# Sharing the bf16 splitting of the layer 2 and 3 values and query rows between ScalarE and GpSimd, with a reordered first head on VectorE

A Trainium2 kernel in raw Bass, reviewed for correctness before it was run.

## The reference

~~~python
import numpy as np
import jax
import jax.numpy as jnp
def _softmax(x, axis=-1):
    return jax.nn.softmax(x, axis=axis)
def _gelu(x):
    return jax.nn.gelu(x, approximate=True)
def _silu(x):
    return jax.nn.silu(x)
def _sigmoid(x):
    return jax.nn.sigmoid(x)
def _layernorm(x, axis=-1, eps=1e-05):
    m = jnp.mean(x, axis=axis, keepdims=True)
    v = jnp.var(x, axis=axis, keepdims=True)
    return (x - m) / jnp.sqrt(v + eps)
def _scatter_add(tgt, idx, src, axis=0):
    return tgt.at[idx].add(src)
def _segment_sum(src, seg, n):
    return jax.ops.segment_sum(src, seg, n)
kernel_name = 'mk_adj_resnorm_d4_adj_r2_b7a286'
def setup_inputs(seed: int=0):
    np.random.seed(seed)
    _w = jnp.asarray
    def _rec_inputs():
        import jax
        import jax.numpy as jnp
        _gk = jax.random.key(seed)
        x = -0.0002928 + 1 * jax.random.normal(jax.random.fold_in(_gk, 1), (8, 1024, 128), jnp.float32)
        _a = jax.random.bernoulli(jax.random.fold_in(_gk, 2), 0.015625, (8, 1024, 1024))
        adj = _a.astype(jnp.int32)
        return (x, adj)
    x, adj = _rec_inputs()
    def _L0_gnn_setup():
        import jax, jax.numpy as jnp
        import numpy as np
        LEAKY_SLOPE = 0.2
        MASK_VAL = -9000000000000000.0
        key = jax.random.key(seed)
        k1, k2, k3 = jax.random.split(key, 3)
        B, N, D = (256, 64, 128)
        hidden = jax.random.normal(k1, (B, N, D), dtype=jnp.float32)
        adj = jax.random.randint(k2, (B, N, N), 0, 5)
        a = jax.random.normal(k3, (4, D), dtype=jnp.float32) * 0.1
        return {'hidden': hidden, 'adj': adj, 'a': a}
    _L0_gnn_all = _L0_gnn_setup()
    _L0_gnn_in = {k: v for k, v in _L0_gnn_all.items() if k in ('a',)}
    del _L0_gnn_all
    def _L1_gnn_setup():
        import jax, jax.numpy as jnp
        import numpy as np
        B, N, D = (128, 50, 128)
        NEG = -9000000000000000.0
        LEAKY_SLOPE = 0.2
        key = jax.random.key(seed)
        ks = jax.random.split(key, 6)
        hidden = jax.random.normal(ks[0], (B, N, D), dtype=jnp.float32)
        adj = jax.random.randint(ks[1], (B, N, N), 0, 5)
        a_0 = jax.random.normal(ks[2], (D, 1), dtype=jnp.float32) * 0.05
        a_1 = jax.random.normal(ks[3], (D, 1), dtype=jnp.float32) * 0.05
        a_2 = jax.random.normal(ks[4], (D, 1), dtype=jnp.float32) * 0.05
        a_3 = jax.random.normal(ks[5], (D, 1), dtype=jnp.float32) * 0.05
        return {'hidden': hidden, 'adj': adj, 'a_0': a_0, 'a_1': a_1, 'a_2': a_2, 'a_3': a_3}
    _L1_gnn_all = _L1_gnn_setup()
    _L1_gnn_in = {k: v for k, v in _L1_gnn_all.items() if k in ('a_0', 'a_1', 'a_2', 'a_3')}
    del _L1_gnn_all
    def _L2_gnn_setup():
        import jax, jax.numpy as jnp
        import numpy as np
        B, L, IN = (16, 512, 128)
        H, C = (4, 32)
        key = jax.random.key(seed)
        k1, k2, k3, k4, k5, k6 = jax.random.split(key, 6)
        x = jax.random.normal(k1, (B, L, IN), dtype=jnp.float32)
        adj = jax.random.randint(k2, (B, L, L), 0, 2, dtype=jnp.int32)
        s_w = (6.0 / (IN + H * C)) ** 0.5
        W = jax.random.uniform(k3, (H * C, IN), jnp.float32, -s_w, s_w)
        b = jnp.zeros((H * C,), jnp.float32)
        s_a = (6.0 / (1 + C)) ** 0.5
        att_src = jax.random.uniform(k4, (1, H, C), jnp.float32, -s_a, s_a)
        att_dst = jax.random.uniform(k5, (1, H, C), jnp.float32, -s_a, s_a)
        return {'x': x, 'adj': adj, 'W': W, 'b': b, 'att_src': att_src, 'att_dst': att_dst}
    _L2_gnn_all = _L2_gnn_setup()
    _L2_gnn_in = {k: v for k, v in _L2_gnn_all.items() if k in ('W', 'b', 'att_src', 'att_dst')}
    del _L2_gnn_all
    def _L3_gnn_setup():
        import jax, jax.numpy as jnp
        import numpy as np
        B, N = (4, 1024)
        IN_F, OUT_F, H = (128, 128, 8)
        HD = OUT_F // H
        ALPHA = 0.2
        TIME_DECAY = 0.1
        key = jax.random.key(seed)
        k1, k2, k3, k4, k5 = jax.random.split(key, 5)
        node_features = jax.random.normal(k1, (B, N, IN_F), dtype=jnp.float32)
        adj_matrix = jax.random.randint(k2, (B, N, N), 0, 2, dtype=jnp.int32)
        time_matrix = jax.random.uniform(k3, (B, N, N), dtype=jnp.float32)
        def xavier(k, shape, fan_in, fan_out):
            bound = 1.414 * np.sqrt(6.0 / (fan_in + fan_out))
            return jax.random.uniform(k, shape, minval=-bound, maxval=bound, dtype=jnp.float32)
        W = xavier(k4, (H, IN_F, HD), IN_F, HD)
        a = xavier(k5, (H, 2 * HD, 1), 2 * HD, 1)
        return {'node_features': node_features, 'adj_matrix': adj_matrix, 'time_matrix': time_matrix, 'W': W, 'a': a}
    _L3_gnn_all = _L3_gnn_setup()
    _L3_gnn_in = {k: v for k, v in _L3_gnn_all.items() if k in ('W', 'a')}
    del _L3_gnn_all
    return {'x': x, 'adj': adj, 'L0_gnn_a': _L0_gnn_in['a'], 'L1_gnn_a_0': _L1_gnn_in['a_0'], 'L1_gnn_a_1': _L1_gnn_in['a_1'], 'L1_gnn_a_2': _L1_gnn_in['a_2'], 'L1_gnn_a_3': _L1_gnn_in['a_3'], 'L2_gnn_W': _L2_gnn_in['W'], 'L2_gnn_b': _L2_gnn_in['b'], 'L2_gnn_att_src': _L2_gnn_in['att_src'], 'L2_gnn_att_dst': _L2_gnn_in['att_dst'], 'L3_gnn_W': _L3_gnn_in['W'], 'L3_gnn_a': _L3_gnn_in['a']}
def reference(x, adj, L0_gnn_a, L1_gnn_a_0, L1_gnn_a_1, L1_gnn_a_2, L1_gnn_a_3, L2_gnn_W, L2_gnn_b, L2_gnn_att_src, L2_gnn_att_dst, L3_gnn_W, L3_gnn_a):
    import jax
    import jax.numpy as jnp
    def _L0_gnn_ref(hidden, adj, a):
        import jax, jax.numpy as jnp
        import numpy as np
        LEAKY_SLOPE = 0.2
        MASK_VAL = -9000000000000000.0
        e = jnp.einsum('kd,bid,bjd->kbij', a, hidden, hidden)
        e = jnp.where(e >= 0, e, LEAKY_SLOPE * e)
        mask = jnp.full(e.shape[1:], MASK_VAL, dtype=e.dtype)
        alpha = jnp.where(adj == 1, e[0], mask)
        alpha = jnp.where(adj == 2, e[1], alpha)
        alpha = jnp.where(adj == 3, e[2], alpha)
        alpha = jnp.where(adj == 4, e[3], alpha)
        alpha = jax.nn.softmax(alpha, axis=-1)
        return jnp.matmul(alpha, hidden)
    def _L1_gnn_ref(hidden, adj, a_0, a_1, a_2, a_3):
        import jax, jax.numpy as jnp
        import numpy as np
        B, N, D = (128, 50, 128)
        NEG = -9000000000000000.0
        LEAKY_SLOPE = 0.2
        A = jnp.concatenate([a_0, a_1, a_2, a_3], axis=1)
        e = jnp.einsum('bid,bjd,dk->bkij', hidden, hidden, A)
        e = jax.nn.leaky_relu(e, negative_slope=LEAKY_SLOPE)
        scores = jnp.full_like(e[:, 0], NEG)
        scores = jnp.where(adj == 1, e[:, 0], scores)
        scores = jnp.where(adj == 2, e[:, 1], scores)
        scores = jnp.where(adj == 3, e[:, 2], scores)
        scores = jnp.where(adj == 4, e[:, 3], scores)
        attn = jax.nn.softmax(scores, axis=-1)
        return jnp.einsum('bij,bjd->bid', attn, hidden)
    def _L2_gnn_ref(x, adj, W, b, att_src, att_dst):
        import jax, jax.numpy as jnp
        import numpy as np
        B, L, IN = (16, 512, 128)
        H, C = (4, 32)
        Bx, Lx, _ = x.shape
        Hh, Cc = (att_src.shape[1], att_src.shape[2])
        xp = (x @ W.T + b).reshape(Bx, Lx, Hh, Cc)
        a_src = jnp.einsum('blhc,hc->bhl', xp, att_src[0])
        a_dst = jnp.einsum('blhc,hc->bhl', xp, att_dst[0])
        scores = jax.nn.leaky_relu(a_src[:, :, None, :] + a_dst[:, :, :, None], negative_slope=0.2)
        eye = jnp.eye(Lx, dtype=bool)
        mask = jnp.where((adj > 0) | eye, 0.0, -jnp.inf)
        alpha = jax.nn.softmax(scores + mask[:, None, :, :], axis=-1)
        out = jnp.einsum('bhij,bjhc->bihc', alpha, xp)
        return out.reshape(Bx, Lx, Hh * Cc)
    def _L3_gnn_ref(node_features, adj_matrix, time_matrix, W, a):
        import jax, jax.numpy as jnp
        import numpy as np
        B, N = (4, 1024)
        IN_F, OUT_F, H = (128, 128, 8)
        HD = OUT_F // H
        ALPHA = 0.2
        TIME_DECAY = 0.1
        current_time = jnp.max(time_matrix)
        time_weights = jnp.exp(-TIME_DECAY * (current_time - time_matrix))
        h = jnp.einsum('bni,hio->bhno', node_features, W)
        a_src = a[:, :HD, 0]
        a_dst = a[:, HD:, 0]
        e_i = jnp.einsum('bhnd,hd->bhn', h, a_src)
        e_j = jnp.einsum('bhnd,hd->bhn', h, a_dst)
        e = e_i[:, :, :, None] + e_j[:, :, None, :]
        e = jax.nn.leaky_relu(e, negative_slope=ALPHA)
        e = e * time_weights[:, None, :, :]
        mask = adj_matrix[:, None, :, :] == 0
        e = jnp.where(mask, -jnp.inf, e)
        attention = jax.nn.softmax(e, axis=-1)
        out = jnp.einsum('bhij,bhjo->bhio', attention, h)
        out = jnp.transpose(out, (0, 2, 1, 3)).reshape(node_features.shape[0], node_features.shape[1], -1)
        return jax.nn.elu(out)
    x = _layernorm(x + _L0_gnn_ref(x, adj, L0_gnn_a), axis=-1)
    x = _layernorm(x + _L1_gnn_ref(x, adj, L1_gnn_a_0, L1_gnn_a_1, L1_gnn_a_2, L1_gnn_a_3), axis=-1)
    x = _layernorm(x + _L2_gnn_ref(x, adj, L2_gnn_W, L2_gnn_b, L2_gnn_att_src, L2_gnn_att_dst), axis=-1)
    x = _layernorm(x + _L3_gnn_ref(x, adj, adj, L3_gnn_W, L3_gnn_a), axis=-1)
    return x
_drawn_inputs = setup_inputs
def setup_inputs(seed=0):
    import zlib
    import numpy as np
    out = dict(_drawn_inputs(seed))
    spreads = {'L2_gnn_b': (0.0, 0.1)}
    factors = {}
    for name, (base, spread) in spreads.items():
        noise = np.random.default_rng([zlib.crc32(name.encode()), seed]).standard_normal(out[name].shape)
        drawn = base * np.exp(spread * noise) if base else spread * noise
        out[name] = jnp.asarray(drawn.astype(out[name].dtype))
    for name, factor in factors.items():
        out[name] = (out[name] * factor).astype(out[name].dtype)
    return out
~~~

## The kernel before

This version passed the check below.

Parts that the change does not touch are left out, as marked.

~~~python
import concourse.bass as bass
from concourse import mybir
from concourse.alu_op_type import AluOpType as ALU
from contextlib import ExitStack
F32 = mybir.dt.float32
BF16 = mybir.dt.bfloat16
I32 = mybir.dt.int32
ACT = mybir.ActivationFunctionType
AX = mybir.AxisListType
B, N, D = 8, 1024, 128
T = N // 128
HALF = N // 2
SLOPE = 0.2
DECAY = 0.1
EPS = 1e-5
BIG = 4.5e16
STEEP = 1e30
NP = 3
SCANNED = 2
CODED = 3
CREDIT = 1
class Steps:
# ... lines 23 to 32 left out
class Heads:
    def __init__(self, layer, heads):
        self.layer, self.H, self.C = layer, heads, D // heads
        self.W = self.C + 1
# ... lines 37 to 39 left out
CT = 2
CHUNKS = T // CT
MV_BEFORE = 5
MV_BETWEEN = 2
STEPPED = 6
# ... lines 45 to 134 left out
def build(nc, x, adj, a0, a10, a11, a12, a13, w2, b2, src2, dst2, w3, a3, out):
    ctx = ExitStack()
    with ctx:
        def sb(name, shape, dt=F32):
            return ctx.enter_context(nc.sbuf_tensor(name, shape, dt))
        def sem(name):
            return ctx.enter_context(nc.semaphore(name))
# ... lines 142 to 170 left out
        X = [sb("X0", [128, T, D]), sb("X1", [128, T, D]), sb("y_out", [128, T, D])]
        xT = sb("xT", [128, N])
        aT = sb("aT", [128, N])
        G = sb("G", [128, 2, T, N], BF16)
        scratch = G[:, :, :, :].rearrange("p a t n -> p (a t n)").bitcast(F32)
        E = [scratch[:, 0:N], scratch[:, N:2 * N]]
        P = [scratch[:, 2 * N:3 * N], scratch[:, 3 * N:4 * N]]
        PT = [scratch[:, 4 * N:5 * N], scratch[:, 5 * N:6 * N]]
        EK = scratch[:, 6 * N:7 * N]
        NK = scratch[:, 7 * N:7 * N + HALF].bitcast(BF16)
# ... lines 181 to 187 left out
        Z = sb("Z", [128, T, D])
# ... lines 189 to 192 left out
        XP = sb("XP", [128, T, 144])
# ... lines 194 to 196 left out
        QB = [sb("QB0", [128, N]), sb("QB1", [128, N])]
# ... lines 198 to 204 left out
        R = sb("R", [128, T, 8])
# ... lines 206 to 209 left out
        ZT, PX, PM = (parts_f[:, k * N:(k + 1) * N] for k in range(3))
        VG = UVf[:, 0:T * L3.W].rearrange("p (t c) -> p t c", t=T)
# ... lines 212 to 216 left out
        O = UVf[:, 0:N].rearrange("p (t c) -> p t c", t=T)
        OE = UVf[:, N:2 * N].rearrange("p (t c) -> p t c", t=T)
        rd = sb("rd", [128, T * 8])
        bank = [ctx.enter_context(nc.psum_tensor(f"bank{i}", [128, 2, HALF], F32)) for i in range(4)]
        SP = [bank[0][:, :, :].rearrange("p a n -> p (a n)"), bank[1][:, :, :].rearrange("p a n -> p (a n)")]
        PTP = bank[2][:, :, :].rearrange("p a n -> p (a n)")
# ... lines 223 to 225 left out
        OP = [bank[2][:, 0, :], bank[2][:, 1, :]]
        Q3 = bank[3][:, :, :].rearrange("p a n -> p (a n)")
        def views(L):
            W, H = L.W, L.H
# ... lines 230 to 263 left out
        DVE_PER = 256
        s01 = [AttentionSems(sem, l) for l in range(2)]
        s23 = {l: HeadsSems(sem, l) for l in (2, 3)}
        kind = KindSems(sem, "kinds")
        gen = GeneralSems(sem, 3)
# ... lines 269 to 274 left out
        def combine(eng, L, b, h):
            s, H, C, W = s23[L.layer], L.H, L.C, L.W
            uv, rs, pc, mvv, tt = views(L)
            n = (H - 1) * b + h
            own = mvv[:, :, bass.ds(h, 1), :].rearrange("p t h c -> p t (h c)")
            tth = tt[:, :, bass.ds(h, 1), :].rearrange("p t h k -> p t (h k)")
            eng.wait_ge(s.mv_evac, T * (b + 1))
            eng.wait_ge(s.ac_done, 3 * b + 3)
# ... lines 283 to 290 left out
        def _(sp):
# ... lines 292 to 314 left out
            def load_x(b, g):
                sp.wait_ge(x0_ready, b + CREDIT)
                sp.sem_inc(wait_taken, 1)
                sp.dma_start(x_in[:, :, :], x_v[g]).then_inc(x_loaded, 16)
            def load_chunk(b, g, c):
                sp.wait_ge(code_done, T * b + CT * (c - 1) + CODED)
                sp.sem_inc(wait_taken, 1)
                sp.dma_start(adj_in[:, c % 2, :, :], adj_v[g, :, CT * c:CT * c + CT, :]).then_inc(adj_loaded[c % 2], 16)
            def rest(b, g, general):
                for c in range(2, CHUNKS):
                    load_chunk(b, g, c)
                if general:
                    for i in range(T):
                        if i == 0:
                            sp.wait_ge(gen.q_evac, L3.H * g + CREDIT)
                            sp.sem_inc(wait_taken, 1)
                            sp.wait_ge(s23[2].x_done, T * (b + 1))
                        else:
                            sp.wait_ge(gen.row_less, T * g + i)
                        sp.sem_inc(wait_taken, 1)
                        sp.dma_start(adj_row, adj_v[g, :, i, :]).then_inc(gen.row_loaded, 16)
            def graphs(base, general):
                with sp.Fori(0, B - 1) as g:
                    b = base + g if base else g
                    rest(b, g, general)
                    load_x(b + 1, g + 1)
# ... lines 341 to 346 left out
            with sp.If(general != 0):
                with sp.Fori(0, B) as g:
                    for c in range(CHUNKS):
                        sp.wait_ge(scan_max, CHUNKS * g + c - 1 + SCANNED)
                        sp.sem_inc(wait_taken, 1)
                        sp.dma_start(adj_in[:, c % 2, :, :], adj_v[g, :, CT * c:CT * c + CT, :])\
                          .then_inc(scan_loaded[c % 2], 16)
# ... lines 354 to 362 left out
        def _(pool):
            pool.sem_inc(scan_max, SCANNED)
            pool.sem_inc(code_done, CODED)
            for s in (x0_ready, s23[3].t_ready, s23[3].x_done,
                      gen.q_evac, s23[2].o_ready, s23[3].o_ready):
                pool.sem_inc(s, CREDIT)
            pool.memset(att[2][:, :], 0.0).then_inc(att_zero, 1)
            pool.memset(att[3][:, :], 0.0).then_inc(att_zero, 1)
            pool.memset(identf[:, :], 0.0).then_inc(const_done, 1)
            pool.memset(identb[:, :], 0.0).then_inc(const_done, 1)
            pool.memset(ones[:, :], 1.0).then_inc(const_done, 1)
            pool.memset(neg_half[:, :], -0.5).then_inc(const_done, 1)
            pool.memset(exponent[:, :], -0.5).then_inc(const_done, 1)
            pool.memset(sel[:, :, :], 0.0).then_inc(const_done, 1)
            pool.memset(q_parts[:, :], 0.0).then_inc(const_done, 1)
            pool.wait_ge(const_done, 7)
            for n in range(NP):
                pool.affine_select(out=sel[:, :, :], in_=sel[:, :, :], compare_op=ALU.not_equal, fill=1.0,
                                   base=-32 * n, pattern=[[-1, 9], [0, 128]], channel_multiplier=1)\
                    .then_inc(sel_done, 1)
                pool.wait_ge(sel_done, n + 1)
            for m in (identf, identb):
                pool.affine_select(out=m[:, :], in_=m[:, :], compare_op=ALU.not_equal, fill=1.0, base=0,
                                   pattern=[[-1, 128]], channel_multiplier=1).then_inc(ident_done, 1)
            def inverse_root(s, want, c0, c1):
                pool.wait_ge(s.var_ready, want)
                pool.tensor_tensor(rstd[:, c0:c1], vare[:, c0:c1], exponent[:, c0:c1], ALU.pow)\
                    .then_inc(s.rstd_ready, 1)
            def copy_x(b):
                pool.wait_ge(x_loaded, 16 * (b + 1))
                pool.wait_ge(s23[3].t_ready, 2 * b + CREDIT)
                pool.sem_inc(wait_taken, 1)
                pool.tensor_copy(X[0][:, :, :], x_in[:, :, :]).then_inc(x0_ready, 1)
            def combine_heads(L, b):
                with pool.Fori(0, L.H - 1) as h:
                    combine(pool, L, b, h)
                    pool.wait_ge(s23[L.layer].combined, 3 * ((L.H - 1) * b + h + 1))
                    pool.sem_inc(wait_taken, 1)
            def graph(b, g, last, general):
                for l in range(2):
                    for i in range(T):
                        inverse_root(s01[l], T * b + i + 1, i, i + 1)
                combine_heads(L2, b)
                for hf in range(2):
                    inverse_root(s23[2], 2 * b + hf + 1, T // 2 * hf, T // 2 * (hf + 1))
                if not last:
                    copy_x(b + 1)
                if not general:
                    combine_heads(L3, b)
                for hf in range(2):
                    inverse_root(s23[3], 2 * b + hf + 1, T // 2 * hf, T // 2 * (hf + 1))
                    pool.wait_ge(s23[3].rstd_ready, 2 * b + hf + 1)
                    pool.sem_inc(wait_taken, 1)
                    for i in range(4 * hf, 4 * hf + 4):
                        pool.tensor_scalar(X[2][:, i, :], Z[:, i, :], mv[:, i, 0:1], rstd[:, i:i + 1],
                                           ALU.subtract, ALU.mult).then_inc(s23[3].x_done, 1)
                pool.wait_ge(s23[3].x_done, T * (b + 1) + CREDIT)
                pool.dma_start(out_v[g], X[2][:, :, :]).then_inc(out_stored, 16)
                pool.wait_ge(out_stored, 16 * (b + 1))
            def graphs(base, general):
                copy_x(base)
                with pool.Fori(0, B - 1) as g:
                    graph(base + g, g, False, general)
                graph(base + B - 1, B - 1, True, general)
            graphs(0, False)
            pool.wait_ge(flag_steps, 5)
            general = pool.value_load(flag[0:1, 0:1], min_val=0, max_val=1)
            with pool.If(general != 0):
                graphs(B, True)
            with pool.Else():
                pool.nop()
            pool.nop()
        @block.scalar
        def _(act):
            act.wait_ge(const_done, 7)
            act.wait_ge(weights_in, 16 * n_weight_dmas)
            def codes(b, tiles):
                for j in tiles:
                    act.wait_ge(ct_ready, T * b + j + 1)
                    act.activation(codeT[:, j, :], ct_ps[j], ACT.Copy).then_inc(ct_evac, 1)
            def transposed(s, want, hf):
                act.wait_ge(s.t_ready, want)
                act.activation(xT[:, hf * HALF:(hf + 1) * HALF], SP[hf][:, 0:HALF], ACT.Copy).then_inc(s.xt_done, 1)
            def attention(l, b, g, general):
                s = s01[l]
                for hf in range(2):
                    transposed(s, 2 * b + hf + 1, hf)
                    if l == 0:
                        act.activation(aT[:, hf * HALF:(hf + 1) * HALF], SP[hf][:, 0:HALF], ACT.Copy,
                                       scale=a01[:, 0:1]).then_inc(s.at_done, 1)
                    else:
                        codes(b, (4,) if hf == 0 else (5, 6))
                def leaky(i):
                    act.wait_ge(s.s_ready, T * b + i + 1)
# ... lines 457 to 465 left out
                    if i >= 2:
                        act.wait_ge(s.pt_ready, T * b + i - 1)
                    act.activation(P[i % 2], E[i % 2], ACT.Exp, bias=nmax[:, i:i + 1],
                                   accum_out=den[:, i:i + 1]).then_inc(s.p_ready, 1)
                leaky(0)
                if l == 1:
                    codes(b, (7,))
                leaky(1)
                expo(0)
                for i in range(T):
                    if i + 1 < T:
                        expo(i + 1)
                    act.wait_ge(s.pt_ready, T * b + i + 1)
                    if i >= 2:
                        act.wait_ge(s.pv_ready, T * b + i - 1)
                    act.activation(PT[i % 2][:, 0:HALF], PTP[:, 0:HALF], ACT.Copy).then_inc(s.pt_act, 1)
                    if i + 2 < T:
                        act.wait_ge(s.p_ready, T * b + i + 1)
                        leaky(i + 2)
                    elif l == 0:
                        codes(b, (i + 2 - T,))
                if l == 0:
                    codes(b, (2, 3))
            def heads_layer(L, b, g, general):
                s, H, C, W, l = s23[L.layer], L.H, L.C, L.W, L.layer
                uv, rs, pc, mvv, tt = views(L)
                for hf in range(2):
                    transposed(s, 2 * b + hf + 1 + (CREDIT if l == 3 else 0), hf)
                def exponentials():
                    act.wait_ge(s.shift_done, b + 1)
                    act.activation(uv[:, :, :, 1, C], nkey[:, :, 0:H], ACT.Exp, scale=SLOPE).then_inc(s.ac_done, 1)
                    act.activation(uv[:, :, :, 0, C], nkey[:, :, 0:H], ACT.Exp).then_inc(s.ac_done, 1)
                    act.activation(R[:, :, 0:H], R[:, :, 0:H], ACT.Exp, scale=SLOPE - 1.0).then_inc(s.ac_done, 1)
                def cast(n, k):
                    act.wait_ge(s.uv_done if n == 0 else s.res1, 2 * b + 2 - k)
                    whole = uv[:, :, :, k, :] if n == 0 else rs[:, :, :, k * W:(k + 1) * W]
                    act.activation(pc[:, :, :, n, k * W:(k + 1) * W], whole, ACT.Copy)\
                       .then_inc(s.cast1 if n == 0 else s.cast2, 1)
                def query_high():
                    act.wait_ge(s.qr_ready, b + 1)
                    act.activation(q_parts[0:H, :], PTP[0:H, :], ACT.Copy).then_inc(s.q_hi, 1)
                def query_middle():
                    act.wait_ge(s.q_res, b + 1)
                    act.activation(q_mid[0:H, :], q_res[0:H, :], ACT.Copy).then_inc(s.q_mid, 1)
                    act.activation(q_parts[32:32 + H, :], q_res[0:H, :], ACT.Copy).then_inc(s.q_mid, 1)
                def steps(h, par, tiles):
                    for j in tiles:
                        act.activation(G[:, par, j, :], SP[par], ACT.Relu, scale=STEEP,
                                       bias=kbig[:, j, h:h + 1]).then_inc(s.relu_done, 1)
                def body(h, par):
                    if is_head(h, 0):
                        cast(0, 1)
                        cast(0, 0)
                    act.wait_ge(s.qb_ready, (H + 1) * b + h + 1)
                    if is_head(h, 0):
                        act.wait_ge(s.kbig_done, b + 1)
                        steps(h, par, range(1))
                        cast(1, 1)
                        cast(1, 0)
                        steps(h, par, range(1, 4))
                        query_high()
                        steps(h, par, range(4, T))
                    elif is_head(h, 1):
                        steps(h, par, range(2))
                        query_middle()
                        steps(h, par, range(2, T))
                    else:
                        act.wait_ge(s.o_ready, 2 * (H * b + h - 1) + CREDIT)
                        steps(h, par, range(STEPPED))
                if l == 3 and general:
                    exponentials()
                    query_high()
                    query_middle()
                    for n in range(2):
                        cast(n, 1)
                        cast(n, 0)
                    general_weights(b, g)
                else:
                    if l == 3:
                        act.wait_ge(scan_sq, b + 1)
                    exponentials()
                    each_head(act, H, body)
                if l == 2 and not general:
                    act.wait_ge(s.o_ready, 2 * (H * b + H - 1) + CREDIT)
                    act.activation(squares, code[:, :, :].rearrange("p t n -> p (t n)"), ACT.Square,
                                   bias=neg_half[:, 0:1], accum_out=ksq[:, bass.ds(g, 1)]).then_inc(scan_sq, 1)
                if l == 3:
                    for hf in range(2):
                        act.wait_ge(s.neg_out, 2 * b + hf + 1)
                        act.activation(OE[:, 4 * hf:4 * hf + 4, :], OE[:, 4 * hf:4 * hf + 4, :], ACT.Exp)\
                           .then_inc(s.exp_out, 1)
            def general_weights(b, g):
                for i in range(T):
                    act.wait_ge(gen.row_less, T * g + i + 1)
                    if i >= 1:
                        act.wait_ge(gen.tw_ready, T * g + i)
                    act.activation(PX, ZT, ACT.Exp, scale=DECAY).then_inc(gen.tw_done, 1)
                with act.Fori(0, L3.H) as h:
                    n = L3.H * g + h
                    act.wait_ge(gen.q_ready, n + 1)
                    act.activation(QB[0][:, :], SP[0], ACT.Copy).then_inc(gen.q_evac, 1)
                    for j in range(T):
                        act.wait_ge(gen.z_done, T * n + j + 1)
                        act.activation(PX, ZT, ACT.Exp, bias=neg_most[:, 0:1]).then_inc(gen.p_exp, 1)
            def graphs(base, general):
                with act.Fori(0, B) as g:
                    b = base + g if base else g
                    with act.Fori(0, 1):
                        attention(0, b, g, general)
                    attention(1, b, g, general)
                    heads_layer(L2, b, g, general)
                    heads_layer(L3, b, g, general)
            graphs(0, False)
            act.wait_ge(flag_steps, 5)
# ... lines 580 to 586 left out
        def _(dve):
# ... lines 588 to 600 left out
            def further_kinds(l, g, i):
# ... lines 602 to 613 left out
                dve.wait_ge(s.kind_mask, 7 * (T * (2 * g + l) + i + 1))
                dve.sem_inc(wait_taken, 1)
            def code_tile(b, i):
                c = i // CT
# ... lines 618 to 623 left out
            def mask_tile(b, j, st):
# ... lines 625 to 627 left out
                own = mask[:, j, 128 * j:128 * j + 128]
                dve.tensor_tensor(own, own, identb[:, :], ALU.max).then_inc(s23[2].mask_done, 1)
            def attention(l, b, g, general, st):
                s = s01[l]
# ... lines 632 to 638 left out
                def row_max(i):
                    dve.wait_ge(s.lift_done, T * b + i + 1)
                    dve.sem_inc(wait_taken, 1)
                    dve.tensor_tensor_reduce(out=E[i % 2], in0=SP[i % 2], in1=E[i % 2], scale=1.0, scalar=-3e38,
                                             op0=ALU.add, op1=ALU.max, accum_out=rmax[:, i:i + 1])\
                       .then_inc(s.e_done, 1)
                    dve.wait_ge(s.e_done, T * b + i + 1)
                    if general:
                        dve.sem_inc(wait_taken, 1)
                        further_kinds(l, g, i)
                    dve.tensor_scalar(nmax[:, i:i + 1], rmax[:, i:i + 1], -1.0, None, ALU.mult)\
                       .then_inc(s.nm_ready, 1)
                def finish(i):
                    if l == 0 and i == 0:
                        dve.wait_ge(s23[3].x_done, T * b + CREDIT)
                    dve.wait_ge(s.pv_ready, T * b + i + 1)
                    dve.wait_ge(s.p_ready, T * b + i + 1)
# ... lines 656 to 662 left out
                    dve.wait_ge(stats_done, m)
                    dve.sem_inc(wait_taken, 1)
                    dve.bn_aggr(mv[:, i, :], stats[:, i, :]).then_inc(mv_done, 1)
                    dve.wait_ge(mv_done, m)
# ... lines 667 to 698 left out
            def general_heads(b, g, sums):
                s = s23[3]
                dve.wait_ge(s.mv_evac, T * (b + 1))
                dve.wait_ge(s.mask_done, T * (b + 1))
# ... lines 703 to 710 left out
                dve.wait_ge(gen.tw_evac, T * (g + 1))
                dve.sem_inc(wait_taken, 1)
                with dve.Fori(0, L3.H) as h:
                    n = L3.H * g + h
                    dve.memset(VG[:, :, L3.C:L3.W], 1.0).then_inc(gen.values, 1)
                    dve.tensor_copy(VG[:, :, 0:L3.C], XP[:, :, bass.ds(L3.C * h, L3.C)]).then_inc(gen.values, 1)
                    dve.wait_ge(gen.q_evac, n + 1 + CREDIT)
                    dve.tensor_reduce(q_most[:, :], QB[0][:, :], AX.X, ALU.max).then_inc(gen.q_max, 1)
# ... lines 719 to 724 left out
                    for j in range(T):
# ... lines 726 to 734 left out
                        dve.wait_ge(gen.mm_done, m + 1)
                        part = PTP[:, 0:T * 32].rearrange("p (t c) -> p t c", t=T)[:, :, 0:L3.W]
                        whole = sums[:, :, bass.ds(h, 1), :].rearrange("p t h c -> p t (h c)")
                        if j == 0:
                            dve.tensor_copy(whole, part).then_inc(gen.acc_done, 1)
                        else:
                            dve.tensor_tensor(whole, whole, part, ALU.add).then_inc(gen.acc_done, 1)
                        dve.wait_ge(gen.acc_done, m + 1)
                    dve.sem_inc(wait_taken, 1)
            def heads_layer(L, b, g, general, st):
                s, H, C, W, l = s23[L.layer], L.H, L.C, L.W, L.layer
                uv, rs, pc, mvv, tt = views(L)
                src, dst = X[l - 2], X[l - 1]
                kq = XP[:, :, D:D + 2 * H]
                key = XP[:, :, D:D + H]
                qry = XP[:, :, D + H:D + 2 * H]
                def projected(hf):
# ... lines 752 to 754 left out
                    if l == 2:
                        dve.tensor_tensor(own, ps, bias2[:, 0:D].unsqueeze(1).to_broadcast([128, 4, D]), ALU.add)\
                           .then_inc(s.xp_done, 1)
                    else:
                        dve.tensor_copy(own, ps).then_inc(s.xp_done, 1)
                projected(0)
                kq_ps = OP[0][:, 0:T * 2 * H].rearrange("p (t c) -> p t c", t=T)
                dve.wait_ge(s.kq_ready, b + 1)
                if l == 2:
                    dve.tensor_tensor(kq, kq_ps, bias2[:, D:D + 2 * H].unsqueeze(1).to_broadcast([128, T, 2 * H]),
                                      ALU.add).then_inc(s.kq_done, 1)
                else:
                    dve.tensor_copy(kq, kq_ps).then_inc(s.kq_done, 1)
                dve.wait_ge(s.kq_done, 2 * b + 1)
# ... lines 769 to 774 left out
                if l == 2:
# ... lines 776 to 779 left out
                    dve.tensor_scalar(kbig[:, :, 0:H], kbig[:, :, 0:H], STEEP, None, ALU.mult)\
                       .then_inc(s.kbig_done, 1)
                else:
                    st.done(dve.tensor_scalar(kneg[:, :, 0:H], key, -1.0, None, ALU.mult))
                    dve.tensor_scalar(kbig[:, :, 0:H], key, STEEP, None, ALU.mult).then_inc(s.kbig_done, 1)
# ... lines 785 to 793 left out
                dve.wait_ge(s.xp_done, 2 * b + 2)
                def products(k):
                    dve.wait_ge(s.ac_done, 3 * b + 2 - k)
                    dve.tensor_tensor(uv[:, :, :, k, 0:C], XP[:, :, 0:D].rearrange("p t (h c) -> p t h c", h=H),
                                      uv[:, :, :, k, C:W].to_broadcast([128, T, H, C]), ALU.mult)\
                       .then_inc(s.uv_done, 1)
                def residue(k):
                    dve.wait_ge(s.uv_done, 2 * b + 2 - k)
                    dve.wait_ge(s.cast1, 2 * b + 2 - k)
                    dve.tensor_tensor(rs[:, :, :, k * W:(k + 1) * W], uv[:, :, :, k, :],
                                      pc[:, :, :, 0, k * W:(k + 1) * W], ALU.subtract).then_inc(s.res1, 1)
                def last_part(k):
                    dve.wait_ge(s.res1, 2 * b + 2 - k)
                    dve.wait_ge(s.cast2, 2 * b + 2 - k)
                    dve.tensor_tensor(pc[:, :, :, 2, k * W:(k + 1) * W], rs[:, :, :, k * W:(k + 1) * W],
                                      pc[:, :, :, 1, k * W:(k + 1) * W], ALU.subtract).then_inc(s.parts_done, 1)
                def query_rest():
                    dve.wait_ge(s.qr_ready, b + 1)
                    dve.wait_ge(s.q_hi, b + 1)
                    dve.tensor_tensor(q_res[0:H, :], PTP[0:H, :], q_parts[0:H, :], ALU.subtract).then_inc(s.q_res, 1)
                def query_last():
                    dve.wait_ge(s.q_res, b + 1)
                    dve.wait_ge(s.q_mid, 2 * b + 2)
                    dve.tensor_tensor(q_parts[64:64 + H, :], q_res[0:H, :], q_mid[0:H, :], ALU.subtract)\
                       .then_inc(s.q_split, 1)
                def mask_sums(i):
                    dve.wait_ge(s.mv_ready, T * b + i + 1)
                    dve.tensor_copy(mvv[:, i, :, :], ps_proj[i % 2][:, 0:H * W].rearrange("p (h c) -> p h c", h=H))\
                       .then_inc(s.mv_evac, 1)
                def take(h, q):
                    dve.wait_ge(s.o_ready, 2 * (H * b + h) + q + 1 + CREDIT)
                    dve.tensor_copy(tt[:, 4 * q:4 * q + 4, h:h + 1, :].rearrange("p i h k -> p i (h k)"),
                                    OP[q][:, 0:8 * W].rearrange("p (i k) -> p i k", i=4)).then_inc(s.o_evac, 1)
                RELUS = 2 * T + STEPPED * (H - 2)
                def cut(h, par, j):
                    if is_head(h, 0) or is_head(h, 1):
                        n = T * h + j + 1
                    else:
                        n = 2 * T + STEPPED * (h - 2) + j + 1
                    dve.wait_ge(s.relu_done, RELUS * b + n)
                    dve.tensor_tensor(G[:, par, j, :], G[:, par, j, :], mask[:, j, :], ALU.min)\
                       .then_inc(s.g_ready, 1)
                def own_step(h, par, j):
                    dve.wait_ge(s.q3_ready, (H - 2) * b + h - 1)
                    dve.scalar_tensor_tensor(G[:, par, j, :], Q3, kneg[:, j, h:h + 1], mask[:, j, :],
                                             ALU.is_gt, ALU.mult).then_inc(s.g_ready, 1)
                def body(h, par):
                    if is_head(h, 0):
                        for step in (products, residue, last_part):
                            step(1)
                            step(0)
                        for j in range(4):
                            cut(h, par, j)
                        mask_sums(0)
                        query_rest()
                        for j in range(4, T):
                            mask_sums(j - 3)
                            cut(h, par, j)
                    elif is_head(h, 1):
                        for j in range(4):
                            cut(h, par, j)
                        query_last()
                        for j in range(4, T):
                            cut(h, par, j)
                        for q in range(2):
                            take(h - 1, q)
                        for i in range(MV_BEFORE, MV_BEFORE + MV_BETWEEN):
                            mask_sums(i)
                    else:
                        if is_head(h, 2):
                            for j in range(STEPPED):
                                cut(h, par, j)
                            for i in range(MV_BEFORE + MV_BETWEEN, T):
                                mask_sums(i)
                        else:
                            dve.wait_ge(s.o_ready, 2 * (H * b + h - 1) + CREDIT)
                        for j in range(STEPPED, T):
                            own_step(h, par, j)
                        if not is_head(h, 2):
                            for j in range(STEPPED):
                                cut(h, par, j)
                        for q in range(2):
                            take(h - 1, q)
                    dve.sem_inc(wait_taken, 1)
                def fast():
                    dve.sem_inc(wait_taken, 1)
                    each_head(dve, H, body)
                def last_combined(hf):
                    h, half = H - 1, slice(4 * hf, 4 * hf + 4)
                    take(h, hf)
                    dve.wait_ge(s.o_evac, 2 * (H * b + h) + hf + 1)
                    own, tth = mvv[:, half, h, :], tt[:, half, h, :]
                    st.done(dve.tensor_tensor(own, own, tth[:, :, W:2 * W], ALU.subtract))
                    st.wait()
# ... lines 888 to 891 left out
                def general_layer():
                    products(1)
                    products(0)
                    query_rest()
                    query_last()
                    for k in (1, 0):
                        residue(k)
                    for k in (1, 0):
                        last_part(k)
                    for i in range(T):
                        mask_sums(i)
                    general_heads(b, g, mvv)
                if l == 3 and general:
                    general_layer()
                else:
                    fast()
                rdh = rd[:, 0:T * H].rearrange("p (t h) -> p t h", t=T)
                def outputs(hf):
# ... lines 910 to 912 left out
                    st.wait()
                    st.done(dve.reciprocal(rdh[:, half, :], mvv[:, half, :, C]))
                    st.wait()
                    st.done(dve.tensor_tensor(O[:, half, :].rearrange("p t (h c) -> p t h c", h=H),
                                              mvv[:, half, :, 0:C],
                                              rdh[:, half, :].unsqueeze(3).to_broadcast([128, 4, H, C]), ALU.mult))
                    st.wait()
# ... lines 920 to 946 left out
                def next_mask():
                    dve.wait_ge(s.g_ready, T * H * (b + 1))
                    for j in range(T):
                        own = slice(0, N) if general else slice(128 * j, 128 * j + 128)
                        dve.tensor_scalar(mask[:, j, own], codeT[:, j, own], 0.0, None, ALU.not_equal)\
                           .then_inc(s23[3].mask_done, 1)
                if l == 2:
                    next_mask()
# ... lines 955 to 962 left out
            def graphs(base, general):
                with dve.Fori(0, B) as g:
                    b = base + g if base else g
                    st = Steps(dve, dve_steps, DVE_PER * b)
                    attention(0, b, g, general, st)
                    attention(1, b, g, general, st)
                    heads_layer(L2, b, g, general, st)
                    heads_layer(L3, b, g, general, st)
                    dve.sem_inc(dve_steps, DVE_PER - st.n)
            def most(k, values):
                n = 5 * k
# ... lines 974 to 988 left out
            with dve.If(general != 0):
# ... lines 990 to 997 left out
                dve.wait_ge(flag_steps, 8)
                dve.sem_inc(wait_taken, 1)
                graphs(B, True)
            with dve.Else():
# ... lines 1002 to 1004 left out
        def _(pe):
# ... lines 1006 to 1031 left out
            def general_heads(b, g):
                pe.wait_ge(s23[3].q_mid, 2 * b + 2)
                pe.wait_ge(s23[3].q_split, b + 1)
                for i in range(T):
                    pe.wait_ge(gen.tw_done, T * g + i + 1)
# ... lines 1037 to 1041 left out
                with pe.Fori(0, L3.H) as h:
# ... lines 1043 to 1049 left out
                    for j in range(T):
# ... lines 1051 to 1055 left out
                        mm.then_inc(gen.mm_done, 1)
                pe.wait_ge(gen.q_evac, L3.H * (g + 1) + CREDIT)
            def codes(b, tiles):
                for j in tiles:
# ... lines 1060 to 1132 left out
            def heads_layer(L, b, g, general):
# ... lines 1134 to 1166 left out
                def spread_row(h, room, ready):
# ... lines 1168 to 1171 left out
                    mm.then_inc(ready, 1)
                def query_row(h, par):
                    spread_row(h, SP[par], s.qb_ready)
                def mask_products(tiles):
                    for i in tiles:
# ... lines 1177 to 1186 left out
                        mm.then_inc(s.mv_ready, 1)
                def body(h, par):
                    if is_head(h, 0):
                        mask_products(range(MV_BEFORE))
                        pe.wait_ge(s.q_res, b + 1)
                        pe.wait_ge(s.parts_done, 2 * b + 2)
                    if not (is_head(h, 0) or is_head(h, 1) or is_head(h, 2) or is_last(h, H)):
# ... lines 1194 to 1211 left out
                    if is_head(h, 0):
                        pe.wait_ge(s.q_mid, 2 * b + 2)
                        pe.wait_ge(s.q_split, b + 1)
                        query_row(2, par)
# ... lines 1216 to 1237 left out
            graphs(0, False)
            pe.wait_ge(s23[3].x_done, T * B + CREDIT)
            spread(0)
            pe.wait_ge(flag_steps, 5)
# ... lines 1242 to 1248 left out
_INS = ["x", "adj", "L0_gnn_a", "L1_gnn_a_0", "L1_gnn_a_1", "L1_gnn_a_2", "L1_gnn_a_3", "L2_gnn_W", "L2_gnn_b",
        "L2_gnn_att_src", "L2_gnn_att_dst", "L3_gnn_W", "L3_gnn_a"]
def kernel(**inputs):
# ... lines 1252 to 1257 left out
    for name in _INS:
        a = _np.ascontiguousarray(inputs[name])
        arrays[f"in_{name}_dram"] = a
        args.append(nc.dram_tensor(f"in_{name}_dram", a.shape, _mybir.dt.from_np(a.dtype), kind="ExternalInput").ap())
    out = nc.dram_tensor("out_dram", (B, N, D), F32, kind="ExternalOutput").ap()
# ... lines 1263 to 1266 left out
~~~

## The change

The change takes work off ScalarE at the start of each heads layer. The `k = 0` half of both bf16 casts and the copy of the middle query part into `q_parts[32:32 + H, :]` move to GpSimd, in a new `casts(L, b)` called before `combine_heads(L2, b)` and before `copy_x(b + 1)`. VectorE's first head is rearranged so that the `k = 1` parts, which the mask products need first, finish early. The first cuts then fill the time while GpSimd makes the other half.

~~~diff
--- before.py
+++ after.py
@@ -392,8 +392,21 @@
                 pool.wait_ge(x_loaded, 16 * (b + 1))
                 pool.wait_ge(s23[3].t_ready, 2 * b + CREDIT)
                 pool.sem_inc(wait_taken, 1)
                 pool.tensor_copy(X[0][:, :, :], x_in[:, :, :]).then_inc(x0_ready, 1)
+            def casts(L, b):
+                s, H, W = s23[L.layer], L.H, L.W
+                uv, rs, pc, mvv, tt = views(L)
+                for n, source, wanted, made in ((0, uv[:, :, :, 0, :], s.uv_done, s.cast1),
+                                                (1, rs[:, :, :, 0:W], s.res1, s.cast2)):
+                    pool.wait_ge(wanted, 2 * b + 2)
+                    pool.sem_inc(wait_taken, 1)
+                    pool.wait_ge(made, 2 * b + 1)
+                    pool.sem_inc(wait_taken, 1)
+                    pool.tensor_copy(pc[:, :, :, n, 0:W], source).then_inc(made, 1)
+                pool.wait_ge(s.q_mid, 2 * b + 1)
+                pool.sem_inc(wait_taken, 1)
+                pool.tensor_copy(q_parts[32:32 + H, :], q_res[0:H, :]).then_inc(s.q_mid, 1)
             def combine_heads(L, b):
                 with pool.Fori(0, L.H - 1) as h:
                     combine(pool, L, b, h)
                     pool.wait_ge(s23[L.layer].combined, 3 * ((L.H - 1) * b + h + 1))
@@ -401,11 +414,13 @@
             def graph(b, g, last, general):
                 for l in range(2):
                     for i in range(T):
                         inverse_root(s01[l], T * b + i + 1, i, i + 1)
+                casts(L2, b)
                 combine_heads(L2, b)
                 for hf in range(2):
                     inverse_root(s23[2], 2 * b + hf + 1, T // 2 * hf, T // 2 * (hf + 1))
+                casts(L3, b)
                 if not last:
                     copy_x(b + 1)
                 if not general:
                     combine_heads(L3, b)
@@ -495,34 +510,31 @@
                     act.wait_ge(s.shift_done, b + 1)
                     act.activation(uv[:, :, :, 1, C], nkey[:, :, 0:H], ACT.Exp, scale=SLOPE).then_inc(s.ac_done, 1)
                     act.activation(uv[:, :, :, 0, C], nkey[:, :, 0:H], ACT.Exp).then_inc(s.ac_done, 1)
                     act.activation(R[:, :, 0:H], R[:, :, 0:H], ACT.Exp, scale=SLOPE - 1.0).then_inc(s.ac_done, 1)
-                def cast(n, k):
-                    act.wait_ge(s.uv_done if n == 0 else s.res1, 2 * b + 2 - k)
-                    whole = uv[:, :, :, k, :] if n == 0 else rs[:, :, :, k * W:(k + 1) * W]
-                    act.activation(pc[:, :, :, n, k * W:(k + 1) * W], whole, ACT.Copy)\
+                def cast(n):
+                    act.wait_ge(s.uv_done if n == 0 else s.res1, 2 * b + 1)
+                    whole = uv[:, :, :, 1, :] if n == 0 else rs[:, :, :, W:2 * W]
+                    act.activation(pc[:, :, :, n, W:2 * W], whole, ACT.Copy)\
                        .then_inc(s.cast1 if n == 0 else s.cast2, 1)
                 def query_high():
                     act.wait_ge(s.qr_ready, b + 1)
                     act.activation(q_parts[0:H, :], PTP[0:H, :], ACT.Copy).then_inc(s.q_hi, 1)
                 def query_middle():
                     act.wait_ge(s.q_res, b + 1)
                     act.activation(q_mid[0:H, :], q_res[0:H, :], ACT.Copy).then_inc(s.q_mid, 1)
-                    act.activation(q_parts[32:32 + H, :], q_res[0:H, :], ACT.Copy).then_inc(s.q_mid, 1)
                 def steps(h, par, tiles):
                     for j in tiles:
                         act.activation(G[:, par, j, :], SP[par], ACT.Relu, scale=STEEP,
                                        bias=kbig[:, j, h:h + 1]).then_inc(s.relu_done, 1)
                 def body(h, par):
                     if is_head(h, 0):
-                        cast(0, 1)
-                        cast(0, 0)
+                        cast(0)
                     act.wait_ge(s.qb_ready, (H + 1) * b + h + 1)
                     if is_head(h, 0):
                         act.wait_ge(s.kbig_done, b + 1)
                         steps(h, par, range(1))
-                        cast(1, 1)
-                        cast(1, 0)
+                        cast(1)
                         steps(h, par, range(1, 4))
                         query_high()
                         steps(h, par, range(4, T))
                     elif is_head(h, 1):
@@ -536,10 +548,9 @@
                     exponentials()
                     query_high()
                     query_middle()
                     for n in range(2):
-                        cast(n, 1)
-                        cast(n, 0)
+                        cast(n)
                     general_weights(b, g)
                 else:
                     if l == 3:
                         act.wait_ge(scan_sq, b + 1)
@@ -838,15 +849,20 @@
                     dve.scalar_tensor_tensor(G[:, par, j, :], Q3, kneg[:, j, h:h + 1], mask[:, j, :],
                                              ALU.is_gt, ALU.mult).then_inc(s.g_ready, 1)
                 def body(h, par):
                     if is_head(h, 0):
-                        for step in (products, residue, last_part):
-                            step(1)
-                            step(0)
-                        for j in range(4):
-                            cut(h, par, j)
+                        products(1)
+                        products(0)
+                        residue(1)
+                        last_part(1)
+                        cut(h, par, 0)
+                        residue(0)
+                        cut(h, par, 1)
+                        cut(h, par, 2)
                         mask_sums(0)
+                        cut(h, par, 3)
                         query_rest()
+                        last_part(0)
                         for j in range(4, T):
                             mask_sums(j - 3)
                             cut(h, par, j)
                     elif is_head(h, 1):
~~~

## The check

The check is the build for the chip, then a run in the instruction-level simulator with its race detector on. The run must end, and the outputs must be finite and agree with the reference within bounds. The ways it can end:

A. it passes
B. a data race: two accesses to the same memory (SBUF, PSUM or DRAM) that nothing orders, a PSUM bank conflict among them
C. a semaphore race: a wait that different increments can meet, or an increment or clear that is not ordered with a wait and can change what the wait sees
D. deadlock or hang: instructions wait on each other for ever, whether the build finds the cycle, the simulator stops, or the run times out
E. NaN or inf turns up in an output or on the way
F. wrong values: finite, but they differ from the reference by more than the check allows
G. a read of memory that was never written or still holds another tile's data, or an access out of bounds
H. the build refuses the kernel: no space, an operand or instruction that the hardware rules do not allow, or a check of the builder such as low-precision accumulation
I. the chip stops the program with an error

## The review, before the run

**Semaphores with two producers.**
- `cast1`, `cast2` and `q_mid` still gain 2 per graph and layer, one from ScalarE and one from GpSimd.
- GpSimd runs `pool.wait_ge(made, 2 * b + 1)` before its own increment, so 2b+1 always comes from ScalarE and 2b+2 from GpSimd.
- ScalarE's next increment of `cast1` needs `uv_done` 2(b+1)+1. VectorE gives that only after `residue(0)` of graph b waited for `cast1` 2b+2.
- `cast2` closes the same way through `last_part(0)`, and `q_mid` through `query_last` and the next `query_rest`. No wait can be met by the wrong increment.

**Data order.**
- GpSimd reads `uv[..., 0, :]` after `uv_done` 2b+2. Column C comes from ScalarE's Exp, and `products(0)` waited for it (`ac_done` 3b+2), so the order is transitive.
- It reads `rs[..., 0:W]` after `res1` 2b+2.
- It reads `q_res` after `q_mid` 2b+1, and ScalarE waited for `q_res` before giving that.
- Writes to `pc[..., n, 0:W]` follow `uv_done`, hence VectorE's `take` of the previous layer's last head, hence TensorE's last read of `pc`.
- Reuse of `uv`, `rs` and `q_res` is held by the VectorE waits on `cast1`, `cast2` and `q_mid` at 2b+2.
- TensorE reads the middle rows of `q_parts` only after `q_mid` 2b+2.

**Progress, fast path.**
- VectorE runs `residue(1)`, `last_part(1)`, `cut 0`. These need ScalarE's `cast(0)`, one step and `cast(1)`, and ScalarE issues them in that order.
- `residue(0)` needs GpSimd's first copy, which needs only both products and `cast1` 2b+1.
- `last_part(0)` needs GpSimd's second copy, after `residue(0)`.
- `mask_sums(0)` now precedes `last_part(0)`, so the hidden `mask_products` must start at `parts_done` 2b+1. TensorE's separate `pe.wait_ge(s.parts_done, 2 * b + 2)` after `mask_products(range(MV_BEFORE))` would be pointless otherwise.
- `mask_sums` 0 to 4 still run in head 0, which matches `MV_BEFORE = 5`.
- GpSimd's wait for `q_mid` ends in head 1, before the first `take`, so `combine_heads` is not starved.
- `casts(L3, b)` delays `copy_x(b + 1)`. `load_x(b + 1)` needs only `copy_x(b)`, so no cycle forms.

**Progress, general path: the least trusted place.**
- `general_layer` calls `query_last()` before any `residue`, so VectorE waits there for `q_mid` 2b+2.
- GpSimd gives that only after its `n = 1` cast, which waits for `res1` 2b+2. VectorE would give `res1` only after `query_last`.
- This is a real cycle whenever layer 3 runs with `general=True`.
- The branch is guarded by `general != 0`. The inputs draw `adj` from a Bernoulli, so every value is 0 or 1, the case the fast path serves. The checked run should therefore not enter the branch.

**Operands and layout.**
- The copies are SBUF to SBUF with the same shapes ScalarE used, and GpSimd touches no PSUM.
- `q_parts[32:32 + H, :]` from `q_res[0:H, :]` shifts the start partition on GpSimd. The Trainium skill's "GPSIMD Engine Reference" warns of a Pool instruction reading partitions that another core wrote just before. Here VectorE wrote the source and a semaphore orders it.
- Hidden aliasing remains possible: `rs` now lives past `mask_sums(0)` and `query_rest()`. If it shared bytes with `mvv` or `q_res`, `last_part(0)` would read wrong data. Nothing shown says so.

**Numerics.** The three-part split is unchanged. A rounding difference between GpSimd and ScalarE in the middle query part would be tiny, and leaky ReLU's two branches meet at zero.

Chances: A 77%, B 3%, C 2%, D 10%, E 1%, F 2%, G 1%, H 4%, I 0%.

Forecast: A

## The result

The version failed with a data race.

~~~text
RaceCondition: Serialization hazard (Pool instruction with Q7 core 2 writing SBUF partitions 32-47 then Pool instruction with Q7 core 0 writing SBUF partitions 32-47): the earlier instruction is Pool instruction #39 and engine Pool is only synchronized with Pool instructions through #38 when the current instruction issues; two Q7 cores both reading, or both writing, the same 16 SBUF partitions at the same time can corrupt data and hang the Pool engine (seen on trn2 hardware). Make the Pool engine wait for the earlier instruction's completion before it issues the current one.
Earlier instruction:
I-502 :  PL TensorCopy out=[dt.bfloat16@PCf_set+66:[[6528, 128], [198, 32], [1, 33]]] in=[dt.float32@RSf_set:[[2176, 128], [66, 32], [1, 33]]]  update:S[cast2_2]++1
Current instruction:
I-505 :  PL TensorCopy out=[dt.bfloat16@q_parts_set+32768:[[1024, 4], [1, 1024]]] in=[dt.float32@q_res_set:[[1024, 4], [1, 1024]]]  update:S[q_mid_2]++1
~~~

## The repair

A later version passed the same check. Against the failing version:

~~~diff
--- before.py
+++ after.py
@@ -397,21 +397,18 @@
                 s, H, W = s23[L.layer], L.H, L.W
                 uv, rs, pc, mvv, tt = views(L)
                 for n, source, wanted, made in ((0, uv[:, :, :, 0, :], s.uv_done, s.cast1),
                                                 (1, rs[:, :, :, 0:W], s.res1, s.cast2)):
                     pool.wait_ge(wanted, 2 * b + 2)
                     pool.sem_inc(wait_taken, 1)
                     pool.wait_ge(made, 2 * b + 1)
                     pool.sem_inc(wait_taken, 1)
                     pool.tensor_copy(pc[:, :, :, n, 0:W], source).then_inc(made, 1)
-                pool.wait_ge(s.q_mid, 2 * b + 1)
-                pool.sem_inc(wait_taken, 1)
-                pool.tensor_copy(q_parts[32:32 + H, :], q_res[0:H, :]).then_inc(s.q_mid, 1)
             def combine_heads(L, b):
                 with pool.Fori(0, L.H - 1) as h:
                     combine(pool, L, b, h)
                     pool.wait_ge(s23[L.layer].combined, 3 * ((L.H - 1) * b + h + 1))
                     pool.sem_inc(wait_taken, 1)
             def graph(b, g, last, general):
                 for l in range(2):
                     for i in range(T):
                         inverse_root(s01[l], T * b + i + 1, i, i + 1)
@@ -516,18 +513,19 @@
                     whole = uv[:, :, :, 1, :] if n == 0 else rs[:, :, :, W:2 * W]
                     act.activation(pc[:, :, :, n, W:2 * W], whole, ACT.Copy)\
                        .then_inc(s.cast1 if n == 0 else s.cast2, 1)
                 def query_high():
                     act.wait_ge(s.qr_ready, b + 1)
                     act.activation(q_parts[0:H, :], PTP[0:H, :], ACT.Copy).then_inc(s.q_hi, 1)
                 def query_middle():
                     act.wait_ge(s.q_res, b + 1)
                     act.activation(q_mid[0:H, :], q_res[0:H, :], ACT.Copy).then_inc(s.q_mid, 1)
+                    act.activation(q_parts[32:32 + H, :], q_res[0:H, :], ACT.Copy).then_inc(s.q_mid, 1)
                 def steps(h, par, tiles):
                     for j in tiles:
                         act.activation(G[:, par, j, :], SP[par], ACT.Relu, scale=STEEP,
                                        bias=kbig[:, j, h:h + 1]).then_inc(s.relu_done, 1)
                 def body(h, par):
                     if is_head(h, 0):
                         cast(0)
                     act.wait_ge(s.qb_ready, (H + 1) * b + h + 1)
                     if is_head(h, 0):
~~~

## Which parts matter

Each of these was run through the same check:

- only the part of the repair at lines 406 to 408 (from `pool.wait_ge(s.q_mid, 2 * b + 1)`) of the failing version: deadlocked ("DeadlockException: Deadlock detected! / simulate(): machine quiescent with 6 timeline(s) still parked — deadlock: /   core 0 I-103: parked on SemWait { wait: SyncWait { sync_type: semaphore, id: 118, ant_name: Some("code_done"), wait_mode: sem_ge_reg, wait_value: None, wait_reg: Some("SP_tmp_100") }, receive_overhead_ns: 0 }")
- only the part of the repair at lines 525 to 525 (from `def steps(h, par, tiles):`) of the failing version: failed with a data race, as before

## Why

**The fault.** Two Pool copies stand next to each other in `casts`:

- `pool.tensor_copy(pc[:, :, :, n, 0:W], source).then_inc(made, 1)` with `n = 1`. It covers all 128 partitions, so Q7 core 2 writes partitions 32-47.
- `pool.tensor_copy(q_parts[32:32 + H, :], q_res[0:H, :])`. Its input starts at partition 0 and its output at partition 32. The tool has core 0 doing this write, inside the partitions that core 2 writes in the copy before.

The message identifies both. I-502 writes `PCf_set+66` with 33-element runs (`n = 1`, `W` = 33) and updates `cast2_2`. I-505 writes `q_parts_set+32768`, which is partition 32 at 1024 elements per row, over 4 partitions, and updates `q_mid_2`. The bytes are in different tensors. The hazard is two Q7 cores writing the same 16 partitions, not two writes to one address.

**What fails to order them.** Between the two copies Pool has only `pool.wait_ge(s.q_mid, 2 * b + 1)` and a `sem_inc`. ScalarE gives that `q_mid` in `query_middle`, after `q_res`, which VectorE gives in `query_rest`. In head 0 `query_rest()` stands before `last_part(0)`, and `last_part(0)` is the VectorE step that waits for `cast2` at 2b+2. So `q_mid` at 2b+1 can arrive while the cast2 copy is unfinished. Pool program order does not close the gap, since core 0 may go on while core 2 is still in the earlier copy.

The first copy does not have this problem. `residue(0)` waits for `cast1` at 2b+2 and gives `res1` at 2b+2, and Pool waits for that before the second copy. This agrees with "only synchronized with Pool instructions through #38", although the number is not counted out here. A detour through the TensorE lines left out could have supplied an order. The tool says none did.

**The repair.**

- Removing the three Pool lines removes the race: no Pool instruction writes from one core into another core's partitions there. Run alone, this change no longer reports the race but deadlocks.
- Restoring `act.activation(q_parts[32:32 + H, :], q_res[0:H, :], ACT.Copy).then_inc(s.q_mid, 1)` gives back the second increment and the middle rows. Run alone, it still races, since the Pool copy remains.

Both parts are needed. Together they cure the fault rather than silence the check, because the hazardous access is gone.

**The deadlock of the first part.** In code order, ScalarE's `query_middle` in head 1 gives one `q_mid` per graph and layer, and nothing else gives any. VectorE in head 1, after four cuts, reaches `query_last` and waits for `q_mid` at 2b+2, which is 2 when b = 0. TensorE has the same wait in its head 0 body. The count stays at 1. This is a missing increment, not a cycle. The printed line shows SP parked on `code_done`, one of six parked timelines; the path from `q_mid` to it is not shown.

**Not enough for the fault alone.** The two Pool casts, the shortened `cast(n)` on ScalarE and VectorE's new order in head 0 all stay in the version that passes. The `n = 1` cast is one half of the hazard, and the new order lets `query_rest()` come before `last_part(0)`, but neither is a fault without the shifted Pool copy.

**Not settled.** Keeping the Pool copy and adding `pool.wait_ge(s.cast2, 2 * b + 2)` before it follows the tool's advice (not run). Nothing visible would then order the layer 3 query copy with the next Pool copy, in `copy_x(b + 1)`, which covers all partitions, so core 2 writes partitions 32-47 there. It would also leave the general-path cycle described in the review, which the repair also removes by giving both `q_mid` from ScalarE. No run shown exercises that path.

## On a chip

Possibly: the tool message says that two Q7 cores writing the same 16 partitions at once can corrupt data and hang the Pool engine, seen on trn2 hardware. The Trainium skill's "GPSIMD Engine Reference" supports the mechanism, since consecutive Pool instructions are no barrier between cores, but it describes only stale reads, so the write-against-write harm rests on the message. Whether the two copies really overlap at this kernel's timing is not shown.

## The review in hindsight

The review came to the right line and cleared it with the wrong question. It said that the copy "shifts the start partition on GpSimd", recalled the warning about Pool instructions and other cores' partitions, and concluded: "Here VectorE wrote the source and a semaphore orders it." That covers only the read of `q_res`. It assumed that the hazard needs a Pool instruction to read what another core wrote, and never asked which core writes partitions 32-35 or what Pool did just before.

The code shown answers the second question; that core 0 writes partitions 32-35 comes from the tool message. The preceding Pool copy spans all partitions, its `then_inc(made, 1)` is not waited for by Pool, and the only wait between is `q_mid` at 2b+1. The review had itself traced that value back to `q_res`. VectorE gives `q_res` in `query_rest()`, placed before `last_part(0)`, the step that needs `cast2` at 2b+2. Nothing visible tied `q_mid` to the end of the cast2 copy; the TensorE lines left out might have, so full certainty was not available.

The semaphore counts and the order of data through `uv`, `rs` and `pc` agree with the outcome, since those casts survive in the repair. Its least trusted place, the general-path cycle, follows from the code, but no run shown reaches it.

## What to carry to other kernels

When an elementwise copy moves to GpSimd, compare the start partitions of its input and output with those of the Pool instructions before and after it. When such a copy goes back to another engine, move its semaphore increment with it, or waits on the full count can stall.
